# A change to a kernel

A Trainium2 kernel in raw Bass. Each change is traced through the code before it is run; then its result is given, and at the end why.

## The inputs

From the reference program:

~~~python
kernel_name = 'mk_conv_seq_d4_conv_nhwc256_ffa9a0'
~~~

The reference program's inputs, by name, type and shape:

~~~text
x: float32 [2, 64, 64, 256]
L0_conv_Wq: float32 [256, 256]
L0_conv_Wk: float32 [256, 256]
L0_conv_Wv1: float32 [256, 256]
L0_conv_Wv2: float32 [256, 256]
L0_conv_Wo: float32 [256, 256]
L0_conv_ln_agg_g: float32 [256]
L0_conv_ln_agg_b: float32 [256]
L0_conv_W1: float32 [256, 512]
L0_conv_b1: float32 [512]
L0_conv_W2: float32 [512, 256]
L0_conv_b2: float32 [256]
L0_conv_ln_out_g: float32 [256]
L0_conv_ln_out_b: float32 [256]
L1_conv_ln_gamma: float32 [256]
L1_conv_ln_beta: float32 [256]
L1_conv_w_q: float32 [256, 256]
L1_conv_b_q: float32 [256]
L1_conv_w_k: float32 [256, 256]
L1_conv_b_k: float32 [256]
L1_conv_w_v: float32 [256, 256]
L1_conv_b_v: float32 [256]
L1_conv_w_p: float32 [256, 256]
L1_conv_b_p: float32 [256]
L2_conv_Wq: float32 [256, 256]
L2_conv_Wk: float32 [256, 256]
L2_conv_Wv1: float32 [256, 256]
L2_conv_Wv2: float32 [256, 256]
L2_conv_Wo: float32 [256, 256]
L2_conv_ln_agg_g: float32 [256]
L2_conv_ln_agg_b: float32 [256]
L2_conv_W1: float32 [256, 512]
L2_conv_b1: float32 [512]
L2_conv_W2: float32 [512, 256]
L2_conv_b2: float32 [256]
L2_conv_ln_out_g: float32 [256]
L2_conv_ln_out_b: float32 [256]
L3_conv_kernel: float32 [3, 3, 256]
~~~

## The kernel

This version passes the check below. Parts that the changes do not touch are left out, as marked.

~~~python
from contextlib import ExitStack
import numpy as np
import concourse.bass as bass
from concourse import mybir
F32 = mybir.dt.float32
F32R = mybir.dt.float32r
ALU = mybir.AluOpType
ACT = mybir.ActivationFunctionType
AX_X = mybir.AxisListType.X
AX_XY = mybir.AxisListType.XY
P = 128
B, N, E, H = 2, 64, 256, 8
D = E // H
# ... lines 14 to 16 left out
R = P // D
BANK = 512
PAIRS = N // 2
GROUPS = N // 4
HD = 5
HPOOL = H - HD
CU = 16
REGIONS = E // 64
EPS_TRI = 1e-5
EPS_GLOBAL = 1e-3
TOK = N * N
# ... lines 28 to 37 stand in the diff
    def slot(self):
        return self.odd % 2
    @property
    def pair(self):
# ... lines 42 to 48 stand in the diff
def slot_after(step, dmas=1):
    return (step.pair + 1) * (16 * dmas) + CREDIT
def credit(nc, sems):
    with nc.Block() as block:
        @block.gpsimd
        def _(pool):
            for sem in sems:
                pool.sem_inc(sem, CREDIT)
# ... lines 57 to 62 left out
def settle(eng, sem):
    eng.sem_inc(sem, 1)
def inverse_root(eng, lib, variance, root, to, tmp, sem, step):
    lib.reciprocal(to, root).then_inc(sem, 1)
    eng.wait_ge(sem, after(step, 5, 1))
    lib.tensor_tensor(tmp, to, to, ALU.mult).then_inc(sem, 1)
    eng.wait_ge(sem, after(step, 5, 2))
    lib.tensor_tensor(tmp, tmp, variance, ALU.mult).then_inc(sem, 1)
    eng.wait_ge(sem, after(step, 5, 3))
    lib.tensor_scalar(tmp, tmp, -0.5, 1.5, ALU.mult, ALU.add).then_inc(sem, 1)
    eng.wait_ge(sem, after(step, 5, 4))
    lib.tensor_tensor(to, to, tmp, ALU.mult).then_inc(sem, 1)
    eng.wait_ge(sem, after(step, 5))
def high_part(lib, to, of):
    return lib.tensor_copy(to, of)
def triangle_layer(nc, consts, x, w, out, name):
    with ExitStack() as ctx:
# ... lines 80 to 83 left out
        psum = ctx.enter_context(nc.psum_tensor(f"{name}_psum", [P, 8, BANK], F32))
# ... lines 85 to 89 left out
        row_mask = sb("row_mask", [P, 2])
        v2 = sb("v2", [P, E, N])
        scores = sb("scores", [P, R * N, N])
        scores_i = scores[:, :, :].rearrange("p (r i) l -> p r i l", r=R)
        neg_max = sb("neg_max", [P, R * N])[:, :]
        neg_max_i = neg_max.rearrange("p (r i) -> p r i", r=R)
# ... lines 96 to 106 left out
        q_diag_all = part(2 * 2 * 4 * R * N)
        q_diag = [q_diag_all[:, k * 8 * R * N:(k + 1) * 8 * R * N].rearrange("p (t l r i) -> p t l r i", t=2, l=4, r=R)
                  for k in range(2)]
        wq, wk, wv2 = (part(KC * E).rearrange("p (k n) -> p k n", k=KC) for _ in range(3))
        group_max = part(R * N)
        at[0] = 0
        v1_diag = part(E * 32)
        prod_d = [part(CU * N) for _ in range(2)]
        prod_p = [part(CU * N) for _ in range(2)]
        a_sb = [part(HPOOL * N) for _ in range(2)]
        probs = part(2 * R * N)
        x_pair, x_res, x_pairT, hn, hT, on = (part(E) for _ in range(6))
        o_sb = part(REGIONS * P).rearrange("p (k i j) -> p k i j", k=REGIONS, i=2)
        reluT = part(F)
# ... lines 121 to 129 stand in the diff
        weights_in, mask_made, b1_mm, b1_made, b_made = (sem(k) for k in ("weights_in", "mask_made", "b1_mm", "b1_made", "b_made"))
        WEIGHTS = 17
        with nc.Block() as block:
            @block.sync
            def _(sp):
                for dst, src in ((wv1, w["Wv1"]), (w1, w["W1"]), (w2, w["W2"])):
                    sp.dma_start(dst[:, :, :], src.rearrange("(k p) n -> p k n", p=P)).then_inc(weights_in, 16)
                wo_rows = w["Wo"].rearrange("(k q g) n -> g q k n", k=REGIONS, g=4)
# ... lines 138 to 154 left out
            def _(dve):
                for i in range(2):
                    ins = nc.vector.tensor_reduce(row_mask[:, i:i + 1],
                                                  eye.rearrange("p (g i q) -> p i g q", g=4, i=2)[:, i], AX_XY, ALU.add)
                ins.then_inc(mask_made, 1)
                dve.wait_ge(b1_mm, 1)
                nc.vector.tensor_tensor(b1[:, :], b1[:, :], psum[:, 0, 0:FC], ALU.subtract).then_inc(b1_made, 1)
                nc.vector.tensor_tensor(agg_b[:, :], agg_b[:, :], b2[:, :], ALU.add).then_inc(b_made, 1)
                dve.wait_ge(b1_made, 1)
                dve.wait_ge(b_made, 1)
                dve.wait_ge(mask_made, 1)
        names = ("qkv_in", "rows_in0", "rows_in1", "cols_in0", "cols_in1", "diag_zero", "xT_mm", "rowT_copy",
                 "colT_copy", "v2_mm", "v2_copy", "qk_mm", "kT_copy", "q0_copy", "q1_copy",
                 "scores_mm", "scores_copy", "group_max", "maxima",
                 "pair_in", "res_in", "v1_diag_zero", "small_set", "pairT_mm",
# ... lines 170 to 176 stand in the diff
        credit(nc, s.values())
        rows_in, cols_in = (s["rows_in0"], s["rows_in1"]), (s["cols_in0"], s["cols_in1"])
        with nc.Fori(0, B) as b:
            def group_steps(eng, body):
                half = b * (GROUPS // 2)
                body(Step(half, -1), None)
                for g in range(2):
                    body(Step(half, g), (0, g))
                with eng.Fori(0, GROUPS // 2 - 2) as i:
# ... lines 186 to 189 left out
            with nc.Block() as block:
# ... lines 191 to 219 left out
                def _(pe):
                    def body(g, where):
# ... lines 222 to 240 left out
                        if where is None or g.odd < GROUPS - 1:
                            if where is None:
                                pe.wait_ge(s["qkv_in"], (b + 1) * 48 + CREDIT)
# ... lines 244 to 270 left out
                def _(act):
                    def body(g, where):
                        nxt = g + 1
                        if where is None or g.odd < GROUPS - 1:
                            act.wait_ge(s["xT_mm"], after(nxt))
                            act.wait_ge(s["qk_mm"], after(nxt - 1))
                            nc.scalar.activation(rowT[:, :, :], psum[:, t_bank[0], :].rearrange("p (k n) -> p k n", k=KC),
                                                 ACT.Copy).then_inc(s["rowT_copy"], 1)
                        if where is not None:
                            i, u = where
                            act.wait_ge(s["v2_mm"], after(g))
                            for odd in range(2):
                                of = v2_psum[N * odd:N * odd + N, :, :]
                                for twice in range(2):
                                    rows = slice(N * twice, N * twice + N)
                                    to = v2[rows, :, bass.ds((i * 2 + u) * 4, 4)].rearrange("p n (a b) -> p b n a", b=2)[:, odd]
                                    ins = nc.scalar.activation(to, of.rearrange("p a n -> p n a"), ACT.Copy)
                            ins.then_inc(s["v2_copy"], 1)
                        if where is None or g.odd < GROUPS - 1:
                            act.wait_ge(s["qk_mm"], after(nxt))
                            act.wait_ge(s["scores_mm"], after(nxt - 2))
                            nc.scalar.activation(kT[nxt.slot][:, :, :],
                                                 psum[:, qk_bank[1], :].rearrange("p (t n) -> p t n", t=2),
                                                 ACT.Copy).then_inc(s["kT_copy"], 1)
                            if where is None:
                                act.wait_ge(s["diag_zero"], b + 1 + CREDIT)
                            for r in range(2):
                                ins = q_copy(nc.scalar, nxt, r)
                            ins.then_inc(s["q0_copy"], 1)
# ... lines 300 to 311 left out
                def _(dve):
                    def body(g, where):
# ... lines 314 to 321 left out
                        if where is None or g.odd < GROUPS - 1:
                            dve.wait_ge(s["qk_mm"], after(nxt))
                            dve.wait_ge(s["kT_copy"], after(nxt))
                            if where is None:
                                dve.wait_ge(s["diag_zero"], b + 1 + CREDIT)
                            dve.wait_ge(s["q0_copy"], after(nxt))
                            for r in range(2, R):
                                rows = slice(D * r, D * r + D)
                                ins = nc.vector.tensor_copy(q_diag[nxt.slot][rows, :, :, r, :],
                                                            psum[rows, qk_bank[0], :].rearrange("p (t l i) -> p t l i", t=2, l=4))
                            ins.then_inc(s["q1_copy"], 1)
# ... lines 333 to 338 left out
                        nc.vector.tensor_tensor(neg_max, neg_max, group_max, ALU.max).then_inc(s["maxima"], 1)
                    def after_maxima(g):
                        return g.number + 2 * b + 2 + CREDIT
                    nc.vector.memset(neg_max, float(np.finfo(np.float32).min)).then_inc(s["maxima"], 1)
                    group_steps(dve, body)
                    last = Step(b * (GROUPS // 2), GROUPS - 1)
                    max_over_l(last, 0, GROUPS - 1)
# ... lines 346 to 361 stand in the diff
                return (0 if e == "D" else HD * D) + ORDINAL[e].index(u) * CU
            def pair_steps(eng, body):
                half = b * HALF
                def straight(n):
                    body(Step(half, n), n + 1 < PAIRS, 0 <= n < PAIRS, 0 <= n - 1 < PAIRS,
                         0 <= n - 2, n)
                for n in range(-1, 2):
                    straight(n)
# ... lines 370 to 375 stand in the diff
                return (n.number + b - 1) * per + nth + CREDIT
            def product_free(n, k, engine):
                units = ORDINAL[engine]
                if k >= 2:
                    return after(n, NU, units[k - 2] + 1)
                return after(n - 1, NU, units[len(units) + k - 2] + 1)
            def slot_after_each(step):
                return after(step, 16)
            with nc.Block() as block:
                @block.sync
                def _(sp):
# ... lines 387 to 394 left out
                    def store(m, i):
                        sp.wait_ge(s["out_ready"], after(m))
                        sp.dma_start(out_toks[bass.ds(b, 1), bass.ds(i, 1)].rearrange("a s p c -> p (a s c)"),
                                     on).then_inc(s["out_stored"], 16)
# ... lines 399 to 404 left out
                    with sp.Fori(0, HALF - 2) as i:
# ... lines 406 to 409 left out
                    for m in range(PAIRS - 4, PAIRS):
                        if m + 2 < PAIRS:
                            load_res(Step(half, m + 2), m + 2)
                        store(Step(half, m), m)
                    sp.wait_ge(s["out_stored"], after(Step(half, PAIRS - 1), 16))
                    settle(sp, s["sp_settled"])
                @block.tensor
                def _(pe):
                    def unit(n, u):
                        if UNITS[u] == "D":
                            k = ORDINAL["D"].index(u)
                            pe.wait_ge(s["d_ready"], after(n, ND, k + 1))
                            src = prod_d[k % 2]
                        else:
                            k = ORDINAL["P"].index(u)
# ... lines 425 to 438 stand in the diff
                        mm.then_inc(s["unit_mm"], 1)
                    def body(n, prep, units, dense, last, i):
                        nxt, prv, old = n + 1, n - 1, n - 2
# ... lines 442 to 448 stand in the diff
                            for k in range(REGIONS):
                                mm = nc.tensor.matmul(psum[:, Y, 0:E], o_sb[:, k].rearrange("p i j -> p (i j)"), wo[:, k, :],
# ... lines 451 to 459 stand in the diff
                            for f in range(FC):
                                nc.tensor.matmul(psum[:, X, 0:E], reluT[:, f * P:f * P + P], w2[:, f, :],
                                                 start=(f == 0), stop=False, skip_group_check=True)
                            for k in range(KC):
                                mm = nc.tensor.matmul(psum[:, X, k * P:k * P + P], hT[:, k * P:k * P + P], eye,
# ... lines 465 to 501 stand in the diff
                            pe.wait_ge(s["relu_ready"], after(prv - 1))
                            for f in range(FC):
                                for k in range(KC):
# ... lines 505 to 523 stand in the diff
                            for f in range(FC):
                                ins = nc.scalar.activation(reluT[:, f * P:f * P + P], psum[:, Z, f * P:f * P + P],
# ... lines 526 to 554 stand in the diff
                            for k in range(KC):
                                ins = nc.scalar.activation(hT[:, k * P:k * P + P], psum[:, Y, k * P:k * P + P], ACT.Identity,
                                                           bias=agg_b[:, k:k + 1], scale=agg_g[:, k:k + 1])
                            ins.then_inc(s["hT_copy"], 1)
                        if prep:
                            act.wait_ge(s["v1_mm"], after(nxt))
# ... lines 561 to 566 stand in the diff
                        for ii in range(2):
                            rows = slice(N * ii, N * ii + N)
                            first = v1_diag[rows, LOW * 32 * upper + 16 * ii:]
                            to = bass.AP(first.tensor, first.offset,
                                         [list(first.ap[0]), [64 * 32, 2], [4 * 32 + 1, 16], [32, 4]])
                            ins = nc.scalar.activation(to, psum[rows, V, E + LOW * upper:E + LOW * upper + LOW].rearrange(
                                "p (k q g) -> p k q g", k=2, g=4), ACT.Copy)
                        return ins
                    pair_steps(act, body)
                @block.vector
                def _(dve):
                    def unit(n, k):
                        c = k * CU
                        if k == 0:
                            dve.wait_ge(s["a_copy"], after(n))
                        dve.wait_ge(s["unit_mm"], product_free(n, k, "D"))
                        nc.vector.tensor_tensor(prod_d[k % 2].rearrange("p (d j) -> p d j", d=CU), v2[:, c:c + CU, :],
                                                psum[:, A[n.slot], (c // D) * N:(c // D + 1) * N].unsqueeze(1).to_broadcast([P, CU, N]),
                                                ALU.mult).then_inc(s["d_ready"], 1)
# ... lines 586 to 596 stand in the diff
                            dve.wait_ge(s["hT_mm"], after(prv - 1))
# ... lines 598 to 610 stand in the diff
                            dve.wait_ge(s["h0_ready"], after(prv))
                            nc.vector.bn_stats(stats1, h0).then_inc(s["stats1"], 1)
                        if last:
                            dve.wait_ge(s["w2_mm"], after(old))
                            nc.vector.bn_stats(stats2, psum[:, X, 0:E]).then_inc(s["stats2"], 1)
# ... lines 616 to 657 stand in the diff
                    def unit(n, k):
                        c = HD * D + k * CU
                        h = c // D - HD
                        if k == 0:
                            pool.wait_ge(s["a_copy"], after(n))
                        pool.wait_ge(s["unit_mm"], product_free(n, k, "P"))
                        nc.gpsimd.tensor_tensor(prod_p[k % 2].rearrange("p (d j) -> p d j", d=CU), v2[:, c:c + CU, :],
                                                a_sb[n.slot][:, h * N:(h + 1) * N].unsqueeze(1).to_broadcast([P, CU, N]),
                                                ALU.mult).then_inc(s["p_ready"], 1)
                    def body(n, prep, units, dense, last, i):
                        old = n - 2
# ... lines 669 to 676 stand in the diff
                            pool.wait_ge(s["scaled"], after(old))
                            nc.gpsimd.tensor_tensor(on, on, out_b[:, :], ALU.add
                                                    ).then_inc(s["out_ready"], 1)
                    pair_steps(pool, body)
        clear(nc, [weights_in, mask_made, b1_mm, b1_made, b_made, *s.values()])
def global_layer(nc, consts, x, w, xn_dram, q_dram, out):
    G = TOK // BANK
    T4 = BANK // P
    PT_SLOTS = 4
    scale = float(np.float32(E) ** np.float32(-0.5))
    with ExitStack() as ctx:
# ... lines 688 to 691 left out
        psum = ctx.enter_context(nc.psum_tensor("global_psum", [P, 8, BANK], F32))
# ... lines 693 to 714 left out
        rstd, root, tmp, variance = (part(T4) for _ in range(4))
# ... lines 716 to 733 left out
        with nc.Block() as block:
# ... lines 735 to 766 left out
            def _(dve):
# ... lines 768 to 773 left out
                nc.vector.tensor_tensor(bp[:, :], bp[:, :], psum[:, 2, 0:E], ALU.add).then_inc(bp_total, 1)
# ... lines 775 to 786 left out
        with nc.Fori(0, B) as b:
# ... lines 788 to 795 left out
            with nc.Block() as block:
# ... lines 797 to 825 left out
                def _(dve):
                    def norm(g):
                        dve.wait_ge(x_loaded[g.slot], slot_after(g))
                        dve.wait_ge(s["centred"], after(g - 1, T4))
                        for t in range(T4):
                            ins = nc.vector.bn_stats(stats[:, 6 * t:6 * t + 6], x_in[g.slot][:, t, :])
                        ins.then_inc(s["stats"], 1)
                        dve.wait_ge(s["stats"], after(g))
                        settle(dve, s["settled"])
                        for t in range(T4):
                            ins = nc.vector.bn_aggr(mv[:, 2 * t:2 * t + 2], stats[:, 6 * t:6 * t + 6])
                        ins.then_inc(s["mean"], 1)
                        dve.wait_ge(s["mean"], after(g))
                        nc.vector.tensor_scalar(variance, mv.rearrange("p (t a) -> p t a", a=2)[:, :, 1], EPS_GLOBAL, None,
                                                ALU.add).then_inc(s["variance"], 1)
                        dve.wait_ge(s["root"], after(g))
                        inverse_root(dve, nc.vector, variance, root, rstd, tmp, s["rstd"], g)
                        dve.wait_ge(s["scaled"], after(g - 1))
                        for t in range(T4):
                            nc.vector.tensor_scalar(centred[:, t, :], x_in[g.slot][:, t, :], mv[:, 2 * t:2 * t + 1],
                                                    rstd[:, t:t + 1], ALU.subtract, ALU.mult).then_inc(s["centred"], 1)
                    def body(g, i, ahead, now):
                        if ahead:
                            norm(g + 1)
                        if now:
                            keys, tiles = bass.ds(i * BANK, BANK), bass.ds(i * T4, T4)
                            dve.wait_ge(s["v_mm"], after(g))
                            dve.wait_ge(s["v_low"], after(g - 1))
                            nc.vector.tensor_copy(v_sum, psum[:, 6:8, :].rearrange("p a (t c) -> p (a t) c", c=E)
                                                  ).then_inc(s["v_sum"], 1)
                            dve.wait_ge(s["k_sum"], after(g, KC))
                            high_part(nc.vector, k_high[:, :, keys], k_sum).then_inc(s["k_high"], 1)
                            dve.wait_ge(s["v_sum"], after(g))
                            high_part(nc.vector, v_high[:, tiles, :], v_sum).then_inc(s["v_high"], 1)
                    group_steps(dve, body)
                @block.gpsimd
                def _(pool):
                    def body(g, i, low):
                        pool.wait_ge(s["centred"], after(g, T4))
                        pool.wait_ge(xn_stored[(g - 2).slot], slot_after(g - 2))
                        pool.wait_ge(s["xT_mm"], after(g - 1))
                        nc.gpsimd.tensor_tensor(xn[g.slot], centred, gamma[:, :].unsqueeze(1).to_broadcast([P, T4, E]),
                                                ALU.mult).then_inc(s["scaled"], 1)
                        pool.wait_ge(s["scaled"], after(g))
                        nc.gpsimd.tensor_tensor(xn[g.slot], xn[g.slot], beta[:, :].unsqueeze(1).to_broadcast([P, T4, E]),
                                                ALU.add).then_inc(s["xn_ready"], 1)
                        if low:
                            split(g - 1, i - 1)
# ... lines 874 to 918 left out
                def _(act):
                    def body(g, i, ahead, now):
                        if now:
                            act.wait_ge(s["xT_mm"], after(g))
                            act.wait_ge(s["v_mm"], after(g - 1))
                            for k in range(KC):
                                nc.scalar.activation(xnT[:, k, :], psum[:, k, :], ACT.Copy).then_inc(s["xT_copy"], 1)
                        if ahead:
                            act.wait_ge(s["variance"], after(g + 1))
                            nc.scalar.activation(root, variance, ACT.Sqrt).then_inc(s["root"], 1)
                        if now:
                            act.wait_ge(s["qk_mm"], after(g))
                            act.wait_ge(q_stored[(g - 2).slot], slot_after(g - 2, KC))
                            for k in range(KC):
                                nc.scalar.activation(qT_out[g.slot][:, k, :], psum[:, 2 + k, :], ACT.Identity,
                                                     bias=bq[:, k:k + 1]).then_inc(s["q_copy"], 1)
                            act.wait_ge(s["k_low"], after(g - 1))
                            for k in range(KC):
                                nc.scalar.activation(k_sum[:, k, :], psum[:, 4 + k, :], ACT.Identity,
                                                     bias=bk[:, k:k + 1]).then_inc(s["k_sum"], 1)
# ... lines 939 to 953 left out
            with nc.Block() as block:
# ... lines 955 to 988 left out
                def _(pe):
                    def body(n, scores, probs, dense, i):
                        nxt, prv = n + 1, n - 1
# ... lines 992 to 1030 left out
                def _(act):
                    def body(n, scores, probs, dense, i):
                        nxt, prv = n + 1, n - 1
                        for c in range(CHUNK):
                            if scores:
                                act.wait_ge(s["scores_mm"], after(nxt, CHUNK, c + 1))
                                if c == 0:
                                    act.wait_ge(s["pT_mm"], after(nxt - 2, CHUNK))
                                nc.scalar.activation(rows[nxt.slot][:, c * BANK:(c + 1) * BANK], psum[:, SB[c % 2], :],
                                                     ACT.Copy).then_inc(s["scores_copy"], 1)
                        if scores:
                            act.wait_ge(s["neg_max"], after(nxt))
                            for e in range(EXPS):
                                part_ = rows[nxt.slot][:, e * (TOK // EXPS):(e + 1) * (TOK // EXPS)]
                                nc.scalar.activation(part_, part_, ACT.Exp, bias=neg_max[nxt.slot], scale=scale,
                                                     accum_out=sums[nxt.slot][:, e:e + 1]).then_inc(s["exp_ready"], 1)
                    tile_steps(act, body)
                @block.vector
                def _(dve):
# ... lines 1050 to 1056 left out
                    def body(n, scores, probs, dense, i):
                        nxt, prv = n + 1, n - 1
# ... lines 1059 to 1109 left out
def conv_layer(nc, consts, x, taps, out):
    G = N // 8
    NP = N + 2
    with ExitStack() as ctx:
# ... lines 1114 to 1117 left out
        psum = ctx.enter_context(nc.psum_tensor("conv_psum", [P, 8, BANK], F32))
# ... lines 1119 to 1149 left out
        with nc.Fori(0, B) as b:
# ... lines 1151 to 1159 left out
            with nc.Block() as block:
# ... lines 1161 to 1208 left out
                def _(act):
                    def body(g, i, ahead, now):
                        if now:
                            act.wait_ge(s["image_copy"], rows_in(g, i))
                            act.wait_ge(s["back_mm"], after(g - 2))
                            for q, (dy, dx) in enumerate(PROD):
                                for k in range(KC):
                                    nc.scalar.activation(prod[g.slot][:, q, k, :].rearrange("p (r c) -> p r c", c=N),
                                                         img[:, k, bass.ds(i * 8 + dy, 8), dx:dx + N], ACT.Copy,
                                                         scale=tap[:, k, dy * 3 + dx:dy * 3 + dx + 1]).then_inc(s["products"], 1)
                        if ahead:
                            nxt = g + 2
                            act.wait_ge(s["xT_mm"], after(nxt))
                            for k in range(KC):
                                nc.scalar.activation(img[:, k, bass.ds((i + 2) * 8 + 1, 8), 1:N + 1],
                                                     psum[:, 2 * nxt.slot + k, :].rearrange("p (r c) -> p r c", c=N), ACT.Copy
                                                     ).then_inc(s["image_copy"], 1)
                        if now and (not isinstance(i, int) or i > 0):
                            send(g - 1)
# ... lines 1228 to 1237 left out
                    def body(g, i, ahead, now):
                        if now:
                            dve.wait_ge(s["image_copy"], rows_in(g, i))
                            dve.wait_ge(s["back_mm"], after(g - 2))
                            for a, (dy, dx) in enumerate(SUMS):
                                for k in range(KC):
                                    to = acc[g.slot][:, k, :].rearrange("p (r c) -> p r c", c=N)
                                    plus = img[:, k, bass.ds(i * 8 + 1, 8), 1:N + 1] if a == 0 else to
                                    if a:
                                        dve.wait_ge(s["summed"], after(g, NS, (a - 1) * KC + k + 1))
                                    nc.vector.scalar_tensor_tensor(
                                        out=to, in0=img[:, k, bass.ds(i * 8 + dy, 8), dx:dx + N],
                                        scalar=tap[:, k, dy * 3 + dx:dy * 3 + dx + 1], in1=plus,
                                        op0=ALU.mult, op1=ALU.add).then_inc(s["summed"], 1)
# ... lines 1252 to 1286 left out
~~~

## The check

Each version is built for the chip and then run in the instruction-level simulator with its race detector on. The run must end, and the outputs must be finite and agree with the reference within bounds. A version can fail by a data race, a semaphore race, a deadlock, NaN or inf, wrong values, a read of memory that it has not written, or a refusal by the build. The simulator fills memory that was never written with NaN and refuses most reads of bytes that still belong to an earlier tile.

## Change 1, to the kernel above

~~~diff
--- before.py
+++ after.py
@@ -28,10 +28,10 @@
 KT = TOK // P
 CHUNK = TOK // BANK
 class Step:
-    def __init__(self, half, odd):
-        self.half, self.odd = half, odd
+    def __init__(self, half, odd, per=2):
+        self.half, self.odd, self.per = half, odd, per
     def __add__(self, k):
-        return Step(self.half, self.odd + k)
+        return Step(self.half, self.odd + k, self.per)
     def __sub__(self, k):
         return self + -k
     @property
@@ -42,7 +42,7 @@
         return self.half + self.odd // 2
     @property
     def number(self):
-        return self.half * 2 + self.odd
+        return self.half * self.per + self.odd
 CREDIT = 96
 def after(step, per=1, nth=None):
     return step.number * per + (per if nth is None else nth) + CREDIT
@@ -121,9 +121,9 @@
         small = sb("small", [P, 80])
         sums = [small[:, 16 + 8 * k:24 + 8 * k] for k in range(2)]
         inv = small[:, 40:48]
-        stats1, stats2, mv1, mv2 = small[:, 48:54], small[:, 54:60], small[:, 60:62], small[:, 62:64]
-        both_vars = small[:, 60:64].rearrange("p (a b) -> p a b", a=2)[:, :, 1]
-        root, inv_root, rstd = (small[:, 64 + 2 * k:66 + 2 * k] for k in range(3))
+        stats1, stats2 = small[:, 48:54], small[:, 54:60]
+        root, near, rstd, shift = (small[:, 60 + 2 * k:62 + 2 * k] for k in range(4))
+        eps = small[:, 70:71]
         x_toks = x.rearrange("b (s i) j c -> b s (i j) c", i=2)
         x_cols = x.rearrange("b r (s j) c -> b s j r c", j=2)
         out_toks = out.rearrange("b (s i) j c -> b s (i j) c", i=2)
@@ -170,7 +170,7 @@
                  "pairT_copy", "v1_mm", "v1_low", "v1_high", "exp_ready", "inv_ready",
                  "probs_ready", "a_mm", "a_copy", "d_ready", "p_ready", "unit_mm",
                  "o_copy", "wo_mm", "h0_ready", "stats1", "mean1", "stats2",
-                 "mean2", "variance", "root", "rstd", "hn_ready", "hT_mm", "hT_copy", "w1_mm",
+                 "mean2", "root", "rstd", "hn_ready", "hT_mm", "hT_copy", "w1_mm",
                  "relu_ready", "w2_mm", "on_ready", "scaled", "out_ready", "out_stored",
                  "settled", "sp_settled")
         s = {k: sem(k) for k in names}
@@ -346,16 +346,17 @@
                     dve.wait_ge(s["maxima"], after_maxima(last))
                     nc.vector.tensor_scalar(neg_max, neg_max, -1.0 / float(np.sqrt(D)), None, ALU.mult
                                             ).then_inc(s["maxima"], 1)
-            UNITS = "DDPDDPDPDDPDDPDP"
+            UNITS = "DDDPDPDPDPDDPDPD"
             NU = len(UNITS)
             ORDINAL = {e: [u for u, what in enumerate(UNITS) if what == e] for e in "DP"}
             ND, NPL = len(ORDINAL["D"]), len(ORDINAL["P"])
             LOW = P
             LAST_LOW = ORDINAL["D"][LOW // CU - 1]
-            A, OW, V, Y, X, Z = (0, 1), (2, 3), 4, 5, 6, 7
+            A, OW, T, V, Y, X, Z = (0, 1), 2, 3, 4, 5, 6, 7
             HALF = PAIRS // 2
-            scratch = psum[:, X, E:E + 4].rearrange("p (a b) -> p a b", a=2)
-            variance, tmp = scratch[:, 0], scratch[:, 1]
+            moments = psum[:, X, E:E + 4]
+            mean_of, var_of = (moments.rearrange("p (a b) -> p b a", b=2)[:, k] for k in range(2))
+            tmp1, tmp2 = (psum[:, X, E + 4 + 2 * k:E + 6 + 2 * k] for k in range(2))
             h0 = psum[:, Y, 0:E]
             def first_channel(u):
                 e = UNITS[u]
@@ -370,6 +371,17 @@
                 with eng.Fori(0, HALF - 2) as i:
                     for u in range(2):
                         body(Step(half + i, 2 + u), True, True, True, True, i * 2 + 2 + u)
+                for n in range(PAIRS - 2, PAIRS + 2):
+                    straight(n)
+            def single_steps(eng, body):
+                first = b * PAIRS
+                def straight(n):
+                    body(Step(first, n, 1), n + 1 < PAIRS, 0 <= n < PAIRS, 0 <= n - 1 < PAIRS,
+                         0 <= n - 2, n)
+                for n in range(-1, 2):
+                    straight(n)
+                with eng.Fori(2, PAIRS - 2) as n:
+                    body(Step(first + n, 0, 1), True, True, True, True, n)
                 for n in range(PAIRS - 2, PAIRS + 2):
                     straight(n)
             def after_root(n, nth=5, per=5):
@@ -425,14 +437,14 @@
                             pe.wait_ge(s["p_ready"], after(n, NPL, k + 1))
                             src = prod_p[k % 2]
                         if u == 0:
-                            pe.wait_ge(s["o_copy"], after(n - 2))
+                            pe.wait_ge(s["o_copy"], after(n - 1))
                             pe.wait_ge(s["v1_low"], after(n))
                         if u == ORDINAL["P"][0]:
                             pe.wait_ge(s["v1_high"], after(n))
                         for at_ in range(CU):
                             c = first_channel(u) + at_
                             region, g = c // N, c % 4
-                            mm = nc.tensor.matmul(psum[32 * g:32 * g + 32, OW[n.slot], region * N:region * N + N],
+                            mm = nc.tensor.matmul(psum[32 * g:32 * g + 32, OW, region * N:region * N + N],
                                                   v1_diag[:, c * 32:c * 32 + 32], src[:, at_ * N:at_ * N + N],
                                                   start=(u == 0 and at_ < 4), stop=(u == NU - 1 and at_ >= CU - 4),
                                                   skip_group_check=True)
@@ -442,7 +454,6 @@
                         if units:
                             unit(n, 0)
                             unit(n, 1)
-                            unit(n, 2)
                         if dense:
                             pe.wait_ge(s["o_copy"], after(prv))
                             pe.wait_ge(s["hT_copy"], after(prv - 1))
@@ -451,9 +462,8 @@
                                                       start=(k == 0), stop=(k == REGIONS - 1))
                             mm.then_inc(s["wo_mm"], 1)
                         if units:
-                            unit(n, 3)
-                            unit(n, 4)
-                            unit(n, 5)
+                            for u in range(2, 6):
+                                unit(n, u)
                         if last:
                             pe.wait_ge(s["relu_ready"], after(old))
                             pe.wait_ge(s["on_ready"], after(old - 1))
@@ -465,37 +475,38 @@
                                                       start=False, stop=(k == KC - 1), skip_group_check=True)
                             mm.then_inc(s["w2_mm"], 1)
                         if units:
-                            unit(n, 6)
-                            unit(n, 7)
+                            for u in range(6, 9):
+                                unit(n, u)
                         if prep:
                             pe.wait_ge(s["pair_in"], slot_after_each(nxt))
                             pe.wait_ge(s["v1_high"], after(nxt - 1))
                             for k in range(KC):
                                 mm = nc.tensor.transpose(psum[:, V, k * P:k * P + P], x_pair[:, k * P:k * P + P], eye)
                             mm.then_inc(s["pairT_mm"], 1)
+                        if units:
+                            unit(n, 9)
+                            unit(n, 10)
+                        if prep:
                             pe.wait_ge(s["probs_ready"], after(nxt))
-                            a_bank = psum[:, A[nxt.slot], :].rearrange("p (t r j) -> p t r j", t=2, r=R)
+                            a_bank = psum[:, T, :].rearrange("p (t r j) -> p t r j", t=2, r=R)
                             for r in range(R):
                                 mm = nc.tensor.transpose(a_bank[:, :, r, :], probs[:, r * P:r * P + P], eye)
                             mm.then_inc(s["a_mm"], 1)
                         if units:
-                            unit(n, 8)
+                            unit(n, 11)
                         if prep:
                             pe.wait_ge(s["pairT_copy"], after(nxt))
                             for k in range(KC):
                                 mm = nc.tensor.matmul(psum[:, V, E:2 * E], x_pairT[:, k * P:k * P + P], wv1[:, k, :],
                                                       start=(k == 0), stop=(k == KC - 1))
                             mm.then_inc(s["v1_mm"], 1)
-                        if units:
-                            unit(n, 9)
-                            unit(n, 10)
                         if dense:
                             pe.wait_ge(s["hn_ready"], after(prv))
                             for k in range(KC):
                                 mm = nc.tensor.transpose(psum[:, Y, k * P:k * P + P], hn[:, k * P:k * P + P], eye)
                             mm.then_inc(s["hT_mm"], 1)
                         if units:
-                            for u in range(11, NU):
+                            for u in range(12, 16):
                                 unit(n, u)
                         if dense:
                             pe.wait_ge(s["hT_copy"], after(prv))
@@ -505,19 +516,11 @@
                                     mm = nc.tensor.matmul(psum[:, Z, f * P:f * P + P], w1[:, k, f * P:f * P + P],
                                                           hT[:, k * P:k * P + P], start=(k == 0), stop=(k == KC - 1))
                             mm.then_inc(s["w1_mm"], 1)
-                    pair_steps(pe, body)
+                    single_steps(pe, body)
                 @block.scalar
                 def _(act):
                     def body(n, prep, units, dense, last, i):
                         nxt, prv, old = n + 1, n - 1, n - 2
-                        if dense:
-                            act.wait_ge(s["unit_mm"], after(prv, NU))
-                            act.wait_ge(s["wo_mm"], after(prv - 1))
-                            for ii in range(2):
-                                ins = nc.scalar.activation(o_sb[:, :, ii, :],
-                                                           psum[:, OW[prv.slot], 0:E].rearrange("p (k j) -> p k j", k=REGIONS),
-                                                           ACT.Copy, scale=row_mask[:, ii:ii + 1])
-                            ins.then_inc(s["o_copy"], 1)
                         if last:
                             act.wait_ge(s["w1_mm"], after(old))
                             act.wait_ge(s["w2_mm"], after(old - 1))
@@ -526,29 +529,42 @@
                                                            ACT.Relu, bias=b1[:, f:f + 1])
                             ins.then_inc(s["relu_ready"], 1)
                         if prep:
-                            act.wait_ge(s["d_ready"], after(nxt - 2, ND))
-                            act.wait_ge(s["a_copy"], after(nxt - 2))
-                            act.wait_ge(s["probs_ready"], after(nxt - 1))
+                            act.wait_ge(s["a_copy"], after(nxt - 1))
                             for c in range(2 * R):
                                 r, ii = divmod(c, 2)
                                 ins = nc.scalar.activation(
-                                    psum[:, A[nxt.slot], c * N:c * N + N],
+                                    psum[:, T, c * N:c * N + N],
                                     scores_i[:, r, bass.ds((i + 1) * 2 + ii, 1), :].rearrange("p a l -> p (a l)"),
                                     ACT.Exp, bias=neg_max_i[:, r, bass.ds((i + 1) * 2 + ii, 1)], scale=1.0 / float(np.sqrt(D)),
                                     accum_out=sums[nxt.slot][:, c:c + 1])
                             ins.then_inc(s["exp_ready"], 1)
+                        if dense or last:
+                            if dense:
+                                act.wait_ge(s["mean1"], after(prv))
+                            if last:
+                                act.wait_ge(s["mean2"], after(old))
+                            nc.scalar.activation(root, var_of, ACT.Sqrt, bias=eps).then_inc(s["root"], 1)
                         if prep:
                             act.wait_ge(s["pairT_mm"], after(nxt))
                             act.wait_ge(s["v1_mm"], after(nxt - 1))
                             nc.scalar.activation(x_pairT, psum[:, V, 0:E], ACT.Copy).then_inc(s["pairT_copy"], 1)
+                        if dense:
+                            act.wait_ge(s["rstd"], after_root(n, 5))
+                            act.wait_ge(s["hT_mm"], after(prv - 1))
+                            nc.scalar.activation(hn, h0, ACT.Identity, bias=shift[:, 0:1], scale=rstd[:, 0:1]
+                                                 ).then_inc(s["hn_ready"], 1)
                         if prep:
                             act.wait_ge(s["a_mm"], after(nxt))
                             act.wait_ge(s["p_ready"], after(nxt - 2, NPL))
-                            nc.scalar.activation(a_sb[nxt.slot], psum[:, A[nxt.slot], HD * N:H * N], ACT.Copy
+                            act.wait_ge(s["d_ready"], after(nxt - 2, ND))
+                            nc.scalar.activation(a_sb[nxt.slot], psum[:, T, HD * N:H * N], ACT.Copy)
+                            nc.scalar.activation(psum[:, A[nxt.slot], 0:HD * N], psum[:, T, 0:HD * N], ACT.Copy
                                                  ).then_inc(s["a_copy"], 1)
-                        if dense or last:
-                            act.wait_ge(s["variance"], after_root(n, 1, 1))
-                            nc.scalar.activation(root, variance, ACT.Sqrt).then_inc(s["root"], 1)
+                        if last:
+                            act.wait_ge(s["rstd"], after_root(n, 5))
+                            act.wait_ge(s["out_stored"], after(old - 1, 16))
+                            nc.scalar.activation(on, psum[:, X, 0:E], ACT.Identity, bias=shift[:, 1:2], scale=rstd[:, 1:2]
+                                                 ).then_inc(s["on_ready"], 1)
                         if dense:
                             act.wait_ge(s["hT_mm"], after(prv))
                             act.wait_ge(s["w2_mm"], after(prv - 1))
@@ -561,6 +577,15 @@
                             act.wait_ge(s["v1_diag_zero"], b + 1 + CREDIT)
                             act.wait_ge(s["unit_mm"], after(nxt - 1, NU, LAST_LOW + 1))
                             put_v1(0).then_inc(s["v1_low"], 1)
+                        if units:
+                            act.wait_ge(s["unit_mm"], after(n, NU))
+                            act.wait_ge(s["wo_mm"], after(n - 1))
+                            for ii in range(2):
+                                ins = nc.scalar.activation(o_sb[:, :, ii, :],
+                                                           psum[:, OW, 0:E].rearrange("p (k j) -> p k j", k=REGIONS),
+                                                           ACT.Copy, scale=row_mask[:, ii:ii + 1])
+                            ins.then_inc(s["o_copy"], 1)
+                        if prep:
                             act.wait_ge(s["unit_mm"], after(nxt - 1, NU))
                             put_v1(1).then_inc(s["v1_high"], 1)
                     def put_v1(upper):
@@ -586,11 +611,12 @@
                     def body(n, prep, units, dense, last, i):
                         nxt, prv, old = n + 1, n - 1, n - 2
                         if isinstance(i, int) and i == -1:
-                            nc.vector.memset(small[:, 60:72], 1.0).then_inc(s["small_set"], 1)
-                            dve.wait_ge(s["small_set"], b + 1 + CREDIT)
+                            nc.vector.memset(psum[:, X, E:E + 8], 1.0).then_inc(s["small_set"], 1)
+                            nc.vector.memset(eps, EPS_TRI).then_inc(s["small_set"], 1)
+                            dve.wait_ge(s["small_set"], b * 2 + 2 + CREDIT)
                         if units:
-                            for k in range(4):
-                                unit(n, k)
+                            for u in range(0, 4):
+                                unit(n, u)
                         if dense:
                             dve.wait_ge(s["wo_mm"], after(prv))
                             dve.wait_ge(s["res_in"], slot_after_each(prv))
@@ -598,13 +624,14 @@
                             nc.vector.tensor_tensor(h0, h0, x_res, ALU.add).then_inc(s["h0_ready"], 1)
                         if units:
                             unit(n, 4)
+                            unit(n, 5)
                         if prep:
                             dve.wait_ge(s["exp_ready"], after(nxt))
                             nc.vector.reciprocal(inv, sums[nxt.slot]).then_inc(s["inv_ready"], 1)
                             dve.wait_ge(s["inv_ready"], after(nxt))
                             dve.wait_ge(s["a_mm"], after(nxt - 1))
                             nc.vector.tensor_tensor(probs.rearrange("p (c l) -> p c l", c=2 * R),
-                                                    psum[:, A[nxt.slot], :].rearrange("p (c l) -> p c l", c=2 * R),
+                                                    psum[:, T, :].rearrange("p (c l) -> p c l", c=2 * R),
                                                     inv.unsqueeze(2).to_broadcast([P, 2 * R, N]), ALU.mult
                                                     ).then_inc(s["probs_ready"], 1)
                         if dense:
@@ -616,42 +643,30 @@
                         if dense:
                             dve.wait_ge(s["stats1"], after(prv))
                             settle(dve, s["settled"])
-                            nc.vector.bn_aggr(mv1, stats1).then_inc(s["mean1"], 1)
+                            nc.vector.bn_aggr(moments[:, 0:2], stats1).then_inc(s["mean1"], 1)
                         if last:
                             dve.wait_ge(s["stats2"], after(old))
                             settle(dve, s["settled"])
-                            nc.vector.bn_aggr(mv2, stats2).then_inc(s["mean2"], 1)
-                        if dense or last:
-                            if dense:
-                                dve.wait_ge(s["mean1"], after(prv))
-                            if last:
-                                dve.wait_ge(s["mean2"], after(old))
-                            nc.vector.tensor_scalar(variance, both_vars, EPS_TRI, None, ALU.add).then_inc(s["variance"], 1)
+                            nc.vector.bn_aggr(moments[:, 2:4], stats2).then_inc(s["mean2"], 1)
                         if units:
-                            unit(n, 5)
                             unit(n, 6)
+                            unit(n, 7)
                         if dense or last:
                             dve.wait_ge(s["root"], after_root(n, 1, 1))
-                            nc.vector.reciprocal(inv_root, root).then_inc(s["rstd"], 1)
+                            nc.vector.reciprocal(near, root).then_inc(s["rstd"], 1)
                             dve.wait_ge(s["rstd"], after_root(n, 1))
-                            nc.vector.tensor_tensor(tmp, variance, inv_root, ALU.mult).then_inc(s["rstd"], 1)
+                            nc.vector.scalar_tensor_tensor(tmp1, var_of, EPS_TRI, near, ALU.add, ALU.mult).then_inc(s["rstd"], 1)
                             dve.wait_ge(s["rstd"], after_root(n, 2))
-                            nc.vector.tensor_tensor(tmp, tmp, inv_root, ALU.mult).then_inc(s["rstd"], 1)
+                            nc.vector.scalar_tensor_tensor(tmp2, tmp1, -0.5, near, ALU.mult, ALU.mult).then_inc(s["rstd"], 1)
                             dve.wait_ge(s["rstd"], after_root(n, 3))
-                            nc.vector.tensor_scalar(tmp, tmp, -0.5, 1.5, ALU.mult, ALU.add).then_inc(s["rstd"], 1)
+                            dve.wait_ge(s["hn_ready"], after(prv - 1))
+                            dve.wait_ge(s["on_ready"], after(old - 1))
+                            nc.vector.scalar_tensor_tensor(rstd, tmp2, 1.5, near, ALU.add, ALU.mult).then_inc(s["rstd"], 1)
                             dve.wait_ge(s["rstd"], after_root(n, 4))
-                            nc.vector.tensor_tensor(rstd, tmp, inv_root, ALU.mult).then_inc(s["rstd"], 1)
-                            dve.wait_ge(s["rstd"], after_root(n, 5))
-                        if dense:
-                            nc.vector.tensor_scalar(hn, h0, mv1[:, 0:1], rstd[:, 0:1], ALU.subtract, ALU.mult
-                                                    ).then_inc(s["hn_ready"], 1)
-                        if last:
-                            dve.wait_ge(s["out_stored"], after(old - 1, 16))
-                            nc.vector.tensor_scalar(on, psum[:, X, 0:E], mv2[:, 0:1], rstd[:, 1:2], ALU.subtract, ALU.mult
-                                                    ).then_inc(s["on_ready"], 1)
+                            nc.vector.scalar_tensor_tensor(shift, mean_of, -1.0, rstd, ALU.mult, ALU.mult).then_inc(s["rstd"], 1)
                         if units:
-                            for k in range(7, ND):
-                                unit(n, k)
+                            unit(n, 8)
+                            unit(n, 9)
                     pair_steps(dve, body)
                 @block.gpsimd
                 def _(pool):
@@ -669,8 +684,8 @@
                         if isinstance(i, int) and i == -1:
                             nc.gpsimd.memset(v1_diag, 0.0).then_inc(s["v1_diag_zero"], 1)
                         if units:
-                            for k in range(NPL):
-                                unit(n, k)
+                            for u in range(0, 6):
+                                unit(n, u)
                         if last:
                             pool.wait_ge(s["on_ready"], after(old))
                             nc.gpsimd.tensor_tensor(on, on, out_g[:, :], ALU.mult).then_inc(s["scaled"], 1)
~~~

### Trace

1. Hunks in order.
- `Step` gains `per`; `number` becomes `half * self.per + odd`.
- `small` is recut: root 60:62, near 62:64, rstd 64:66, shift 66:68, eps 70:71. The names mv1, mv2, both_vars and inv_root go.
- Semaphore "variance" goes.
- `UNITS` is reordered. Banks become A=(0,1), OW=2, T=3, V=4, Y=5, X=6, Z=7. moments, tmp1 and tmp2 sit in X at E..E+8.
- `single_steps` is added for PE.
- PE: one OW bank, transposes into T, units regrouped.
- ACT: o_copy moves to the end of its body for n; exp goes to T; Sqrt moves up with bias eps; hn and on become activations; T is copied to a_sb and A.
- DVE: memsets of X and eps, bn_aggr into X, a root chain of fused ops, units regrouped. Pool: a loop rename.

2. Do PE's counts match the other engines? Take PAIRS=32, HALF=16. `pair_steps` gives number = 2(16b+i)+2+u, so 32b+2 to 32b+29 inside its loop. `single_steps` gives `Step(first + n, 0, 1)`, number = 32b+n, with n from 2 to 29. Both have straight trips -1..1 and 30..33. `__add__` carries `per`, so nxt, prv and old are right. In the PE loop odd is always 0, so a slot would be stuck at 0. PE's changed lines index `OW`, `T`, `V`, `Y`, `X`, `Z` and `prod_d[k % 2]`, none by a step's slot. The trips agree.

3. `UNITS` = D at 0,1,2,4,6,8,10,11,13,15 and P at 3,5,7,9,12,14: ND=10, NPL=6. That is 160 D channels = HD*D and 96 P channels. `LAST_LOW` = ORDINAL["D"][7] = 11. Channels 128 and up are used by D units 13 and 15 and by P units from 3. The v1_high wait is at u=3, ahead of all of them. put_v1(0) waits for 12 units, and units 12 to 15 read only upper channels. DVE runs k 0-3, 4-5, 6-7, 8-9 and Pool 0-5, each once.

4. One OW bank: can unit 0 of n+1 clear a result not yet copied? Unit 0 waits `s["o_copy"], after(n - 1)`. ACT's o_copy(n) waits `unit_mm, after(n, NU)` and `wo_mm, after(n - 1)`, which protects both OW and o_sb. It is raised for n=0..31, 32 times per b. PE's wo at body n waits o_copy(prv). The start flags touch the first matmul of each of the four quadrants only; the Trainium skill's PSUM page says later columns with clear bits are overwritten, so each region starts clean.

5. Bank T. Exp(nxt) waits `a_copy, after(nxt - 1)`. DVE reads T after exp_ready; PE writes it after probs_ready; ACT reads it after a_mm. The dropped waits on probs_ready(nxt-1) are implied: a_copy follows a_mm, which follows probs_ready. The dropped d_ready wait returns before the copy into A: `d_ready, after(nxt - 2, ND)`, so DVE has finished that slot; during the copy DVE may read the other A bank. The a_sb copy has no increment, but the next ACT instruction carries a_copy, and the PSUM page calls ACT's queue strict FIFO with the increment on the producing instruction. a_sb is protected by p_ready(nxt-2). sums[nxt.slot] was read two steps earlier.

6. Bank X: PE writes 0:E there, DVE and ACT use E..E+8. The PSUM page warns that two engines in one bank and quadrant collide whatever the columns. PE's w2(old) waits on_ready(old-1). ACT raises that in body n-1 after `rstd, after_root(n, 5)`, so the whole root chain, including the read of mean_of, is over. Body 1 has no `last`, so body 2's on_ready wait is met by credit. There relu_ready(0) closes it: relu waits w1_mm(0), behind hT_copy, hT_mm, hn_ready(0), and that behind rstd 5 of body 1. In the other direction, DVE waits w2_mm(old) before bn_stats and both bn_aggr. ACT's Sqrt waits mean1 and mean2, and DVE does not touch X until root. ACT's `on` read finishes before the next w2, and DVE touches X next only after that w2.

7. Initial values. Body 1 reads var_of column 1 without mean2: the memset of 1.0 over X E:E+8 supplies it. Body 33 has no dense, so column 0 is stale from body 32, while w2's start has cleared bits. The PSUM page says start clears bits, not data, and unwritten bytes stay readable. That column feeds nothing. eps is memset by DVE, which waits `b * 2 + 2 + CREDIT` (two increments per b) long before mean1, which ACT awaits.

8. Operands. `scalar_tensor_tensor` for tmp1 takes var_of from PSUM and near from SBUF; tmp2, rstd and shift likewise have one PSUM tensor each. All PSUM outputs are fp32. bias and scale are [P,1] SBUF columns.

9. Arithmetic. tmp1=(var+eps)·near, tmp2=-0.5·tmp1·near, rstd=(tmp2+1.5)·near: the old Newton step. shift=-mean·rstd, so scale·x+bias equals the old subtract and multiply. The root index is (32b+n+b-1), with 33 bodies per b, n=1..33. It matches.

10. Reuse of small buffers. rstd and shift wait hn_ready(prv-1) and on_ready(old-1), the readers of the body before. root is rewritten after mean1 or mean2, which DVE issues after its wait on the first rstd count. The last shift op has no wait on DVE; the next bn_aggr comes after wo_mm(prv) and w2_mm, which PE reaches behind hT_copy or on_ready, hence behind rstd 5. hn is protected by hT_mm(prv-1); `on` by out_stored(old-1).

11. Banks V, Y, Z. pairT waits v1_high(n), so ACT has left V; v1 matmuls wait pairT_copy. In Y, ACT reads h0 after rstd 5, so after DVE's add and bn_stats; PE's hT waits hn_ready, and wo waits hT_copy(prv-1). In Z, w1 waits relu_ready(prv-1).

12. Is there a cycle? Middle trip n. PE units 0,1 need d_ready 1,2. wo needs o_copy(n-1), from ACT's previous body. DVE k=2,3 need units 0 and 1 only, then h0 needs wo. PE units 2-5 need D k2,k3 and P k0,k1. w2 needs relu(old), first in ACT's body. DVE k4,k5 need units 2 and 4. Exp needs only the earlier a_copy, so probs follows; then DVE waits w2, which sits after unit 5. k6,k7 need units 6 and 8, past w2. Units 9,10 use P k3 and D k6. The transposes need probs; unit 11 uses k7. v1 needs pairT_copy, which ACT reaches after Sqrt, after both means. hT needs hn, which needs root and rstd; DVE is past k7 by then. k8,k9 need units 10 and 11; P k4,k5 need 7 and 9. Then hT_copy, 12 units, v1_low, all units, o_copy, v1_high. No link points backward.

13. Weighing. SP's load lines and part of Pool's are left out; their semaphores keep their names and counts. The riskiest new access is the moments in X beside w2's matmuls, closed by `on_ready, after(old - 1)` and, on body 2, by relu_ready; the stale column of body 33 is a smaller doubt. The forecast is a pass.

Verdict before the run: it passes the check (chance of passing: 85 in 100).

### Result

The version passed the check. It also gave the right result on a Trainium2 chip.

## Why change 1 passed

A near version read memory that it had not written, or went out of bounds:

~~~text
RuntimeError: Attempt to read data for sbuf tensor tri0_small (id: 22) accessed memory that's uninitialized
~~~

From that version to this one:

~~~diff
--- before.py
+++ after.py
@@ -611,4 +611,8 @@
                     def body(n, prep, units, dense, last, i):
                         nxt, prv, old = n + 1, n - 1, n - 2
+                        if isinstance(i, int) and i == -1:
+                            nc.vector.memset(psum[:, X, E:E + 8], 1.0).then_inc(s["small_set"], 1)
+                            nc.vector.memset(eps, EPS_TRI).then_inc(s["small_set"], 1)
+                            dve.wait_ge(s["small_set"], b * 2 + 2 + CREDIT)
                         if units:
                             for u in range(0, 4):
~~~

The easiest place to break was initial contents. The change moves epsilon into the Sqrt bias, `nc.scalar.activation(root, var_of, ACT.Sqrt, bias=eps)`, and `eps` is `small[:, 70:71]`. In the printed code only `nc.vector.memset(eps, EPS_TRI)` writes that column. DVE raises `small_set` twice per b and waits for `b * 2 + 2 + CREDIT`, before any `mean1`, and ACT awaits `mean1` before that Sqrt.

The near version lacks this block. Its message names `tri0_small` as read while uninitialized. The message does not name the instruction; likely it is this Sqrt reading `eps`, because the other recut columns, `root`, `near`, `rstd` and `shift`, are each written before they are read. The message shows it: this read of unwritten memory is refused.

The same block writes 1.0 to `psum[:, X, E:E + 8]`. Body 1 is `dense` but not `last`, so its Sqrt reads the second `var_of` column before any `bn_aggr(moments[:, 2:4], stats2)` of the first b. The message does not reach that read; a version with only this memset missing is not shown.

In the kernel before the change, epsilon was an immediate, `EPS_TRI` in a `tensor_scalar`, and needed no memory; `memset(small[:, 60:72], 1.0)` covered the first read of the second variance column, which then lay in `small`.

The moments also share bank X with w2's matmuls; `on_ready, after(old - 1)` and `w2_mm, after(old)` keep those accesses apart, with `relu_ready, after(old)` in place of the first on body 2.

The trace in hindsight. The forecast was right. Step 7 decided it: it follows body 1's read of the second `var_of` column to the memset of 1.0, and `eps` to its memset and the wait on two increments per b. Those are the lines that the near version lacks. Step 6 closes the bank X sharing.

The recount agrees: ND=10, NPL=6, `LAST_LOW`=11, and 33 root bodies per b.

The result settles the doubt left open over the stale column of body 33: reading it did no harm. The SP and Pool lines, marked in step 13 as left out, rested on unchanged names and counts; the pass fits that.

To carry over. When a change turns an immediate constant into a bias operand held in memory, or moves a statistic into another buffer, find the write of every byte that the first, partial trip reads, and the wait that orders that write before the reader.
